# A change to a kernel

A Trainium2 kernel in Tile for eight cores. Each change is traced through the code before it is run; then its result is given, and at the end why.

## The inputs

From the reference program:

~~~python
kernel_name = 'mk_seq_postln_d1_jaxref_r4_8a79c0'
~~~

The reference program's inputs, by name, type and shape, before any split over the cores:

~~~text
L0_attn_hidden_states: bfloat16 [8, 1024, 256]
L0_attn_w_in: bfloat16 [1024, 256]
L0_attn_w_conv: bfloat16 [512, 1, 4]
L0_attn_w_xproj: bfloat16 [96, 512]
L0_attn_w_dt: bfloat16 [512, 64]
L0_attn_b_dt: bfloat16 [512]
L0_attn_A_log: bfloat16 [512, 16]
L0_attn_D: bfloat16 [512]
L0_attn_w_out: bfloat16 [256, 512]
L0_ffn_W_qkv: bfloat16 [256, 768]
L0_ffn_b_qkv: bfloat16 [768]
L0_ffn_W_gate: bfloat16 [256, 8]
L0_ffn_b_gate: bfloat16 [8]
L0_ffn_W_experts: bfloat16 [8, 256, 256]
L0_ffn_b_experts: bfloat16 [8, 256]
~~~

## The kernel

This version passes the check below.

~~~python
from contextlib import ExitStack
from concourse import mybir
AL = mybir.AluOpType
AF = mybir.ActivationFunctionType
AX = mybir.AxisListType
BF = mybir.dt.bfloat16
F32 = mybir.dt.float32
ET = mybir.EngineType
L = 1024
T = 128
NT = L // T
NS = 16
SAFE = 70.0
EPS = 1e-5
def input_shard_spec():
    return {"L0_attn_hidden_states": (("core_a", "core_b", "hbm"), None, None)}
class Threads:
    def __init__(self):
        self.slot = 0
        self.live = []
    def add(self, gen, prio):
        self.live.append([prio, self.slot, gen])
        self.live.sort(key=lambda t: t[0])
    def run(self, budget):
        for t in list(self.live):
            while budget > 0 and t[1] <= self.slot:
                try:
                    wait, cost = next(t[2])
                except StopIteration:
                    self.live.remove(t)
                    break
                t[1] = self.slot + wait
                budget -= cost
        self.slot += 1
def kernel(tc, ins, outs):
    with tc.manual_schedule(engines={ET.PE, ET.Activation, ET.DVE, ET.Pool}):
        body(tc, ins, outs)
def body(tc, ins, outs):
    nc = tc.nc
    out = outs[0]
    V, S, G, PE = nc.vector, nc.scalar, nc.gpsimd, nc.tensor
    x_in = ins["L0_attn_hidden_states"]
    w_in, w_conv = ins["L0_attn_w_in"], ins["L0_attn_w_conv"]
    w_xproj, w_dt, b_dt = ins["L0_attn_w_xproj"], ins["L0_attn_w_dt"], ins["L0_attn_b_dt"]
    A_log, Dp, w_out = ins["L0_attn_A_log"], ins["L0_attn_D"], ins["L0_attn_w_out"]
    W_qkv, b_qkv = ins["L0_ffn_W_qkv"], ins["L0_ffn_b_qkv"]
    W_gate, b_gate = ins["L0_ffn_W_gate"], ins["L0_ffn_b_gate"]
    W_e, b_e = ins["L0_ffn_W_experts"], ins["L0_ffn_b_experts"]
    combd = nc.dram_tensor("combd", [NT, 8 * T], BF)
    cdram = nc.dram_tensor("cdram", [NT, NS * T], BF)
    with ExitStack() as st:
        P1 = st.enter_context(tc.sbuf_pool(name="persist", bufs=1))
        W2 = st.enter_context(tc.sbuf_pool(name="work", bufs=2))
        stm = st.enter_context(ExitStack())
        WM = stm.enter_context(tc.sbuf_pool(name="mamba", bufs=2, side="right"))
        st0 = st.enter_context(ExitStack())
        P0 = st0.enter_context(tc.sbuf_pool(name="startup", bufs=1))
        psA = st.enter_context(tc.psum_pool(name="psA", bufs=2))
        psB = st.enter_context(tc.psum_pool(name="psB", bufs=2))
        psC = st.enter_context(tc.psum_pool(name="psC", bufs=1))
        def big(name="big"):
            return psA.tile([128, 1024], F32, tag="big", name=name)
        def dbxt(name="dbx"):
            return psB.tile([128, 512], F32, tag="dbx", name=name)
        def yt(name="y"):
            return psC.tile([128, 512], F32, tag="y", name=name)
        def pvt(name="pv"):
            return psC.tile([128, 512], F32, tag="pv", name=name)
        wcb = P0.tile([128, 4, 4], BF, name="wcb")
        nc.sync.dma_start(out=wcb[:], in_=w_conv[:, :, :].rearrange("(b p) o k -> p b (o k)", p=128))
        wi = P0.tile([128, 8, 256], BF, name="wi")
        wiv = w_in[:, :].rearrange("(b p) h -> p b h", p=128)
        nc.scalar.dma_start(out=wi[:, 0:4], in_=wiv[:, 0:4])
        xs = P1.tile([128, 8, 256], BF, name="xs")
        xv = x_in[0].rearrange("(b p) h -> p b h", p=128)
        nc.sync.dma_start(out=xs[:, 0:2], in_=xv[:, 0:2])
        alog = P0.tile([128, 4, 16], BF, name="alog")
        nc.scalar.dma_start(out=alog[:], in_=A_log[:, :].rearrange("(b p) n -> p b n", p=128))
        wx = P0.tile([96, 512], BF, name="wx")
        nc.sync.dma_start(out=wx[0:64, :], in_=w_xproj[0:64, :])
        nc.sync.dma_start(out=wx[64:80, :], in_=w_xproj[80:96, :])
        nc.sync.dma_start(out=wx[80:96, :], in_=w_xproj[64:80, :])
        wdt = P0.tile([128, 4, 64], BF, name="wdt")
        nc.sync.dma_start(out=wdt[:], in_=w_dt[:, :].rearrange("(b p) r -> p b r", p=128))
        bdtb = P0.tile([128, 4], BF, name="bdtb")
        db = P0.tile([128, 4], BF, name="db")
        with nc.allow_non_contiguous_dma(reason="small vectors"):
            nc.sync.dma_start(out=bdtb[:], in_=b_dt[:].rearrange("(b p) -> p b", p=128))
            nc.sync.dma_start(out=db[:], in_=Dp[:].rearrange("(b p) -> p b", p=128))
        nc.sync.dma_start(out=xs[:, 2:8], in_=xv[:, 2:8])
        nc.sync.dma_start(out=wi[:, 4:8], in_=wiv[:, 4:8])
        wo = P0.tile([128, 2, 512], BF, name="wo")
        nc.sync.dma_start(out=wo[:], in_=w_out[:, :].rearrange("(b p) d -> p b d", p=128))
        wq = P0.tile([128, 2, 512], BF, name="wq")
        nc.sync.dma_start(out=wq[:], in_=W_qkv[:, 0:512].rearrange("(b p) d -> p b d", p=128))
        wvg = P1.tile([128, 2, 264], BF, name="wvg")
        bvg = P1.tile([1, 264], BF, name="bvg")
        bqk = P0.tile([128, 8], BF, name="bqk")
        ident = P1.tile([128, 128], BF, name="ident")
        V.memset(ident[:], 1.0)
        G.affine_select(out=ident[:], in_=ident[:], pattern=[[-1, 128]], compare_op=AL.is_equal,
                        fill=0.0, base=0, channel_multiplier=1)
        wqk = P1.tile([128, 2, 2, NS, 32], BF, name="wqk")
        V.memset(wqk[:].rearrange("p a b c d -> p (a b c d)").bitcast(F32), 0.0)
        for _ in range(7):
            warm = yt("warm")
            PE.matmul(out=warm[:], lhsT=wqk[:, 0, 0, 0:4, :].rearrange("p a b -> p (a b)"),
                      rhs=wqk[:, 0].rearrange("p a b c -> p (a b c)")[:, 0:512], start=True, stop=True)
        xT = P0.tile([128, 2, L + 4], BF, name="xT")
        V.memset(xT[:, :, 0:3], 0.0)
        V.memset(bqk[:], 0.0)
        neghalf = P1.tile([128, 2], F32, name="neghalf")
        V.memset(neghalf[:], -0.5)
        ones1 = P1.tile([1, 128], BF, name="ones1")
        V.memset(ones1[:], 1.0)
        nc.sync.dma_start(out=wvg[:, :, 0:256], in_=W_qkv[:, 512:768].rearrange("(b p) d -> p b d", p=128))
        bq4 = b_qkv[0:512].rearrange("(qk g s i) -> s i qk g", qk=2, g=4, s=4)
        with nc.allow_non_contiguous_dma(reason="small"):
            nc.sync.dma_start(out=wvg[:, :, 256:264], in_=W_gate[:, :].rearrange("(b p) d -> p b d", p=128))
            for s in range(4):
                for q_ in range(2):
                    nc.sync.dma_start(out=bqk[32 * s:32 * s + 16, 4 * q_:4 * q_ + 4], in_=bq4[s, :, q_, :])
        nc.sync.dma_start(out=bvg[:, 0:256], in_=b_qkv[512:768].unsqueeze(0))
        nc.sync.dma_start(out=bvg[:, 256:264], in_=b_gate[:].unsqueeze(0))
        Apos = P1.tile([128, 4, 16], F32, name="Apos")
        S.activation(out=Apos[:], in_=alog[:], func=AF.Exp)
        Ad = WM.tile([128, 4, NS, 128], BF, name="Ad", bufs=1)
        def make_Ad(b):
            G.affine_select(out=Ad[:, b], in_=Apos[:, b, :].unsqueeze(2).to_broadcast([128, NS, 128]),
                            pattern=[[0, NS], [-1, 128]], compare_op=AL.is_equal, fill=0.0, base=0, channel_multiplier=1)
        make_Ad(0)
        dconv = P0.tile([128, 4, 4, 128], BF, name="dconv")
        for b in range(4):
            V.tensor_tensor(out=dconv[:, b], in0=ident[:].unsqueeze(1).to_broadcast([128, 4, 128]),
                            in1=wcb[:, b, :].unsqueeze(2).to_broadcast([128, 4, 128]), op=AL.mult)
        vaug = P1.tile([128, 8, NS, 32], BF, name="vaug")
        def load_xT(b0, nb):
            ps = big("xTp")
            for hb in range(2):
                for i in range(nb):
                    PE.matmul(out=ps[:, hb * 512 + i * 128: hb * 512 + (i + 1) * 128],
                              lhsT=xs[:, b0 + i, hb * 128:(hb + 1) * 128], rhs=ident[:], start=True, stop=True)
            S.copy(out=xT[:, :, 3 + b0 * 128: 3 + (b0 + nb) * 128],
                   in_=ps[:].rearrange("p (h t) -> p h t", h=2)[:, :, 0:nb * 128])
        load_xT(0, 2)
        wf = P0.tile([128, 4, 2, 4, 128], BF, name="wf")
        for b in range(4):
            ps = big("wfp")
            for hb in range(2):
                PE.matmul(out=ps[:, hb * 512:(hb + 1) * 512], lhsT=wi[:, b, hb * 128:(hb + 1) * 128],
                          rhs=dconv[:, b].rearrange("p k d -> p (k d)"), start=True, stop=True)
            o = wf[:, b].rearrange("p h k d -> p (h k d)")
            if b % 2 == 0:
                V.tensor_scalar(out=o, in0=ps[:], scalar1=0.5, scalar2=None, op0=AL.mult)
            else:
                S.activation(out=o, in_=ps[:], func=AF.Copy, scale=0.5)
        wxT = P1.tile([128, 4, 96], BF, name="wxT")
        ps = dbxt("wxp")
        for b in range(4):
            PE.matmul(out=ps[:, b * 96:(b + 1) * 96], lhsT=wx[:, b * 128:(b + 1) * 128], rhs=ident[0:96, 0:96],
                      start=True, stop=True)
        V.tensor_copy(out=wxT[:].rearrange("p b c -> p (b c)"), in_=ps[:, 0:384])
        wdT = P1.tile([64, 512], BF, name="wdT")
        ps = dbxt("wdp")
        for b in range(4):
            PE.matmul(out=ps[0:64, b * 128:(b + 1) * 128], lhsT=wdt[:, b, :], rhs=ident[:], start=True, stop=True)
        S.copy(out=wdT[:], in_=ps[0:64, 0:512])
        bdt = P1.tile([128, 4], F32, name="bdt")
        dd = P1.tile([128, 4], F32, name="dd")
        ddiag = P1.tile([128, 4, 128], BF, name="ddiag")
        wr = P0.tile([128, 2, 512], BF, name="wr")
        hs = P1.tile([128, 4, L], BF, name="hs")
        gt = P1.tile([128, 4, L], BF, name="gt")
        delta = P1.tile([128, 4, L], BF, name="delta")
        dtT = P1.tile([80, L], BF, name="dtT")
        Btok = P1.tile([128, NT, NS], F32, name="Btok")
        def silu_a(ps, n):
            th = P0.tile([128, 512], F32, tag="th", name="th", bufs=2)
            S.activation(out=th[:, 0:n], in_=ps, func=AF.Tanh)
            return th
        def silu_b(o, th, ps, n):
            V.scalar_tensor_tensor(out=o, in0=th[:, 0:n], scalar=1.0, in1=ps, op0=AL.add, op1=AL.mult)
        def hs_mm(ps, b, t0, n, lo, hi):
            kh = [(k, hb) for k in range(4) for hb in range(2)]
            for i in range(lo, hi):
                k, hb = kh[i]
                PE.matmul(out=ps[:, 0:n], lhsT=wf[:, b, hb, k, :], rhs=xT[:, hb, t0 + k: t0 + k + n],
                          start=(i == 0), stop=(i == 7))
        def g_mm(ps, b, t0, n):
            for hb in range(2):
                PE.matmul(out=ps[:, 0:n], lhsT=wr[:, hb, b * 128:(b + 1) * 128],
                          rhs=xT[:, hb, t0 + 3: t0 + 3 + n], start=(hb == 0), stop=(hb == 1))
        def pre_x(t0, n):
            ps = big("xdbl")
            for b in range(4):
                PE.matmul(out=ps[0:80, 0:n], lhsT=wxT[:, b, 0:80], rhs=hs[:, b, t0:t0 + n], start=(b == 0), stop=(b == 3))
            nb = n // 128
            for i in range(nb):
                tb = t0 // 128 + i
                for b in range(4):
                    PE.matmul(out=ps[:, 512 + i * NS: 512 + (i + 1) * NS], lhsT=hs[:, b, tb * 128:(tb + 1) * 128],
                              rhs=wxT[:, b, 80:96], start=(b == 0), stop=(b == 3))
            S.copy(out=dtT[:, t0:t0 + n], in_=ps[0:80, 0:n])
            V.tensor_copy(out=Btok[:, t0 // 128:t0 // 128 + nb, :],
                          in_=ps[:, 512:512 + nb * NS].rearrange("p (b n) -> p b n", n=NS))
            for c in range(t0 // T, (t0 + n) // T):
                nc.sync.dma_start(out=cdram[c].rearrange("(n t) -> n t", n=NS), in_=dtT[64:80, c * T:(c + 1) * T])
        def pre_d(t0, n, b0):
            ps = big("dtp")
            for i in range(2):
                PE.matmul(out=ps[:, i * 512: i * 512 + n], lhsT=wdT[:, (b0 + i) * 128:(b0 + i + 1) * 128],
                          rhs=dtT[0:64, t0:t0 + n], start=True, stop=True)
            for i in range(2):
                S.activation(out=delta[:, b0 + i, t0:t0 + n], in_=ps[:, i * 512: i * 512 + n], func=AF.Softplus,
                             bias=bdt[:, b0 + i:b0 + i + 1])
        def pre_gen(t0, n, gparts):
            load_xT(t0 // 128, n // 128)
            yield 1, 400
            pend = None
            for b in range(4):
                ps = pvt("inp")
                hs_mm(ps, b, t0, n, 0, 3)
                if pend:
                    pend()
                yield 0, 480
                hs_mm(ps, b, t0, n, 3, 6)
                yield 0, 480
                hs_mm(ps, b, t0, n, 6, 8)
                th = silu_a(ps[:, 0:n], n)
                yield 1, 400
                gs = []
                for t1, m in gparts:
                    pg = big("rsp")
                    g_mm(pg, b, t1, m)
                    tg = silu_a(pg[:, 0:m], m)
                    if not gs:
                        silu_b(hs[:, b, t0:t0 + n], th, ps[:, 0:n], n)
                    gs.append(1)
                    if len(gparts) > 1 and len(gs) == 1:
                        yield 1, 400
                        silu_b(gt[:, b, t1:t1 + m], tg, pg[:, 0:m], m)
                    else:
                        def pend(b=b, t1=t1, m=m, tg=tg, pg=pg):
                            silu_b(gt[:, b, t1:t1 + m], tg, pg[:, 0:m], m)
                yield 1, 400
            pend()
            pre_x(t0, n)
            yield 2, 700
            pre_d(t0, n, 0)
            yield 1, 400
            pre_d(t0, n, 2)
            pre_done.update(range(t0 // T, (t0 + n) // T))
            yield 1, 400
        zl = P1.tile([128, 4, NS], F32, name="zl")
        x1 = P1.tile([128, 8, 256], BF, name="x1")
        x1T = P1.tile([128, 2, L], BF, name="x1T")
        qk = P1.tile([128, 8, L], BF, name="qk")
        lg = P1.tile([128, 8, 8], F32, name="lg")
        comb = P1.tile([128, 8, 8], F32, name="comb")
        combb = P1.tile([128, 8, 8], BF, name="combb")
        woT = P1.tile([128, 4, 256], BF, name="woT")
        bqf = P1.tile([128, 8], F32, name="bqf")
        nm = P1.tile([128, 32], F32, name="nm")
        blkf = P1.tile([128, 4], F32, name="blkf")
        blk = P1.tile([128, 4], BF, name="blk")
        flag = P1.tile([1, 1], mybir.dt.int32, name="flag")
        def defer(n, fn):
            def gen():
                yield n, 0
                fn()
            g_ = gen()
            next(g_)
            th_.live.append([-1, th_.slot + n, g_])
            th_.live.sort(key=lambda t: t[0])
        chunk = {}
        pre_done = {0, 1}
        chunk_ready = set()
        def mprep_gen(j):
            t0 = j * T
            while j not in pre_done:
                yield 1, 0
            cb = WM.tile([128, NS, T], BF, tag="cb", name="cb")
            nc.sync.dma_start(out=cb[:].rearrange("p n t -> p (n t)"),
                              in_=cdram[j].unsqueeze(0).to_broadcast([128, NS * T]))
            Bd = WM.tile([128, NS, 128], BF, tag="Bd", name="Bd")
            G.affine_select(out=Bd[:], in_=Btok[:, j, :].unsqueeze(2).to_broadcast([128, NS, 128]),
                            pattern=[[0, NS], [-1, 128]], compare_op=AL.is_equal, fill=0.0, base=0, channel_multiplier=1)
            u = WM.tile([128, 4, T], BF, tag="u", name="u", bufs=1)
            V.tensor_tensor(out=u[:], in0=delta[:, :, t0:t0 + T], in1=hs[:, :, t0:t0 + T], op=AL.mult)
            uT = WM.tile([128, 512], BF, tag="uT", name="uT")
            chunk[j] = (cb, Bd, uT)
            yield 1, 0
            ps = big("uTp")
            for b in range(4):
                PE.matmul(out=ps[:, b * 128:(b + 1) * 128], lhsT=u[:, b, :], rhs=ident[:], start=True, stop=True)
            S.copy(out=uT[:], in_=ps[:, 0:512])
            chunk_ready.add(j)
            yield 1, 250
        steps = [(j, b) for j in range(NT) for b in range(4)]
        NSTEP = len(steps)
        atile, wtile, ztile, zctile, ytile = {}, {}, {}, {}, {}
        def dA(i, h):
            j, b = steps[i]
            if h == 0:
                atile[i] = WM.tile([128, NS, T], F32, tag="a", name="a", bufs=3)
            ps = big("ad")
            for n in range(8):
                PE.matmul(out=ps[:, n * T:(n + 1) * T], lhsT=Ad[:, b, 8 * h + n, :], rhs=delta[:, b, j * T:(j + 1) * T],
                          start=True, stop=True)
            S.activation(out=atile[i][:, 8 * h:8 * h + 8, :].rearrange("p n t -> p (n t)"), in_=ps[:], func=AF.Exp,
                         scale=-1.0)
        def wmem(i):
            j, b = steps[i]
            a = atile[i]
            if j > 0:
                w = WM.tile([128, NS], BF, tag="w", name="w", bufs=3)
                V.tensor_tensor(out=w[:], in0=a[:, :, 0], in1=zl[:, b, :], op=AL.mult)
                wtile[i] = w
            V.memset(a[:, :, 0:1], 0.0)
        dxt = {}
        def dbx(i, q):
            if i >= NSTEP:
                return
            j, b = steps[i]
            cb, Bd, uT = chunk[j]
            dx = dbxt()
            n0 = 4 * q
            PE.matmul(out=dx[:], lhsT=uT[:, b * 128:(b + 1) * 128],
                      rhs=Bd[:, n0:n0 + 4, :].rearrange("p n t -> p (n t)"), start=True, stop=(j == 0))
            if j > 0:
                PE.matmul(out=dx[:].rearrange("p (n t) -> p n t", n=4)[:, :, 0], lhsT=ident[:],
                          rhs=wtile[i][:, n0:n0 + 4], start=False, stop=True)
            dxt[(i, q)] = dx
        def scan(i, q):
            if q == 0:
                ztile[i] = WM.tile([128, NS, T], BF, tag="z", name="z", bufs=2)
            z, a = ztile[i], atile[i]
            V.tensor_tensor_scan(out=z[:, 4 * q:4 * q + 4, :].rearrange("p n t -> p (n t)"),
                                 data0=a[:, 4 * q:4 * q + 4, :].rearrange("p n t -> p (n t)"),
                                 data1=dxt.pop((i, q))[:], initial=0.0, op0=AL.mult, op1=AL.add)
        def zmul(i, h):
            j, b = steps[i]
            zc = WM.tile([128, 8, T], BF, tag="zc", name="zc", bufs=4)
            G.tensor_tensor(out=zc[:], in0=ztile[i][:, 8 * h:8 * h + 8, :], in1=chunk[j][0][:, 8 * h:8 * h + 8, :], op=AL.mult)
            zctile[(i, h)] = zc
        def ysum(i, h):
            j, b = steps[i]
            if b == 0 and h == 0:
                ytile[j] = yt()
            yp = ytile[j][:, b * T:(b + 1) * T]
            if h == 0:
                PE.matmul(out=yp, lhsT=ddiag[:, b, :], rhs=hs[:, b, j * T:(j + 1) * T], start=True, stop=False)
            zc = zctile.pop((i, h))
            for n in range(8):
                PE.matmul(out=yp, lhsT=ident[:], rhs=zc[:, n, :], start=False, stop=(h == 1 and n == 7))
        def ln_stats(r, tag):
            stt = W2.tile([128, 6], F32, tag="bst" + tag, name="bst")
            mv = W2.tile([128, 2], F32, tag="bmv" + tag, name="bmv")
            rs = W2.tile([128, 1], F32, tag="brs" + tag, name="brs")
            V.bn_stats(out=stt[:], in_=r)
            V.bn_aggr(out=mv[:], in_=stt[:])
            G.tensor_scalar(out=rs[:], in0=mv[:, 1:2], scalar1=EPS, scalar2=1.0, op0=AL.add, op1=AL.mult)
            G.tensor_tensor(out=rs[:], in0=rs[:], in1=neghalf[:, 0:1], op=AL.pow)
            return mv, rs
        posted = set()
        def post_gen(j):
            t0 = j * T
            yg = W2.tile([128, 4, T], BF, tag="yg", name="yg")
            V.tensor_tensor(out=yg[:], in0=ytile[j][:].rearrange("p (b t) -> p b t", b=4), in1=gt[:, :, t0:t0 + T], op=AL.mult)
            yield 1, 0
            po = big("po")
            for b in range(4):
                PE.matmul(out=po[:, 0:256], lhsT=yg[:, b, :], rhs=woT[:, b, :], start=(b == 0), stop=(b == 3))
            yield 1, 430
            r = W2.tile([128, 256], F32, tag="r", name="r")
            V.tensor_tensor(out=r[:], in0=po[:, 0:256], in1=xs[:, j, :], op=AL.add)
            mv, rs = ln_stats(r[:], "a")
            yield 5, 0
            V.tensor_scalar(out=x1[:, j, :], in0=r[:], scalar1=mv[:, 0:1], scalar2=rs[:], op0=AL.subtract, op1=AL.mult)
            yield 1, 0
            ps = big("x1Tp")
            for hb in range(2):
                PE.matmul(out=ps[:, hb * 128: (hb + 1) * 128], lhsT=x1[:, j, hb * 128:(hb + 1) * 128], rhs=ident[:],
                          start=True, stop=True)
            S.copy(out=x1T[:, :, t0:t0 + T], in_=ps[:, 0:256].rearrange("p (h t) -> p h t", h=2))
            yield 2, 150
            for qk_ in range(2):
                ps = big("qkp")
                for g in range(4):
                    for kb in range(2):
                        PE.matmul(out=ps[:, g * T:(g + 1) * T],
                                  lhsT=wqk[:, kb, qk_, 4 * g:4 * g + 4, :].rearrange("p h i -> p (h i)"),
                                  rhs=x1T[:, kb, t0:t0 + T], start=(kb == 0), stop=(kb == 1))
                def addb(ps=ps, qk_=qk_):
                    V.tensor_tensor(out=qk[:, 4 * qk_:4 * qk_ + 4, t0:t0 + T],
                                    in0=ps[:, 0:512].rearrange("p (g t) -> p g t", g=4),
                                    in1=bqf[:, 4 * qk_:4 * qk_ + 4].unsqueeze(2).to_broadcast([128, 4, T]), op=AL.add)
                defer(1, addb)
                yield 1, 430
            ps = big("vp")
            for kb in range(2):
                PE.matmul(out=ps[:, 0:264], lhsT=x1T[:, kb, t0:t0 + T], rhs=wvg[:, kb, :], start=(kb == 0), stop=False)
            PE.matmul(out=ps[:, 0:264], lhsT=ones1[:], rhs=bvg[:], start=False, stop=True)
            S.copy(out=vaug[:, j, :, 0:16], in_=ps[:, 0:256].rearrange("p (h d) -> p h d", h=NS))
            defer(1, lambda: V.tensor_copy(out=lg[:, j, :], in_=ps[:, 256:264]))
            posted.add(j)
            yield 2, 350
            sq = W2.tile([128, 8, T], BF, tag="sq", name="sq", bufs=1)
            G.tensor_tensor(out=sq[:], in0=qk[:, :, t0:t0 + T], in1=qk[:, :, t0:t0 + T], op=AL.mult)
            yield 5, 0
            ps = big("sqn")
            for g in range(8):
                PE.matmul(out=ps[:, 4 * g:4 * g + 4], lhsT=sq[:, g, :], rhs=blk[:], start=True, stop=True)
            yield 1, 100
            if j == 0:
                V.tensor_copy(out=nm[:], in_=ps[:, 0:32])
            else:
                V.tensor_tensor(out=nm[:], in0=nm[:], in1=ps[:, 0:32], op=AL.max)
            if j == NT - 1:
                yield 1, 0
                yield from guard_gen()
        def gate(a, b):
            n = b - a
            sh = [128, n, 8]
            m8 = W2.tile([128, 8, 8], F32, tag="m8", name="m8")[:, 0:n]
            e8 = W2.tile([128, 8, 8], F32, tag="e8", name="e8")[:, 0:n]
            mk = W2.tile([128, 8, 8], F32, tag="mk", name="mk")[:, 0:n]
            s8 = W2.tile([128, 8], F32, tag="s8", name="s8")[:, 0:n]
            for i in range(n):
                V.max(out=m8[:, i, :], in_=lg[:, a + i, :])
            V.tensor_tensor(out=e8, in0=lg[:, a:b, :], in1=m8[:, :, 0:1].to_broadcast(sh), op=AL.subtract)
            S.activation(out=e8, in_=e8, func=AF.Exp)
            yield 2, 0
            V.tensor_reduce(out=s8, in_=e8, op=AL.add, axis=AX.X)
            V.reciprocal(out=s8, in_=s8)
            V.tensor_tensor(out=mk, in0=lg[:, a:b, :], in1=m8[:, :, 1:2].to_broadcast(sh), op=AL.is_ge)
            V.tensor_tensor(out=e8, in0=e8, in1=mk, op=AL.mult)
            V.tensor_tensor(out=comb[:, a:b, :], in0=e8, in1=s8.unsqueeze(2).to_broadcast(sh), op=AL.mult)
            V.tensor_copy(out=combb[:, a:b, :], in_=comb[:, a:b, :])
            yield 1, 0
        acco = None
        late = {}
        pending = []
        adone = {}
        def flush():
            while pending:
                pending.pop(0)()
        def job(g, q0, qn, segs, addn):
            groups, cur, used = [], [], 0
            total = sum(n for _, _, n in segs)
            ng = -(-total // 512)
            size = -(-total // (ng * 128)) * 128
            for kb, qa, n in segs:
                while n:
                    m = min(n, size - used)
                    cur.append((kb, qa, m, used))
                    used += m
                    qa += m
                    n -= m
                    if used == size:
                        groups.append((cur, used))
                        cur, used = [], 0
            if cur:
                groups.append((cur, used))
            lastk, firstk = {}, {}
            for grp, _ in groups:
                for kb, qa, m, off in grp:
                    for c in range(qa, qa + m, 128):
                        firstk.setdefault(c, kb)
                        lastk[c] = kb
            box = {}
            for gi, (grp, used) in enumerate(groups):
                if any(kb == 7 for kb, _, _, _ in grp) and 7 not in posted:
                    flush()
                    yield from wait_post(7)
                pts = []
                for pr in range(2):
                    if pr == 0 and len(pending) >= 2:
                        pending.pop(0)()
                    sc = big("sc")
                    scv = sc[:].rearrange("p (h c) -> p h c", h=2)
                    for kb, qa, m, off in grp:
                        for h in range(2):
                            s = 2 * pr + h
                            PE.matmul(out=scv[:, h, off:off + m],
                                      lhsT=qk[32 * s:32 * s + 32, 4 + g, kb * 128:(kb + 1) * 128],
                                      rhs=qk[32 * s:32 * s + 32, g, qa:qa + m], start=True, stop=True,
                                      tile_position=(32 * s, 0), skip_group_check=True)
                    pt = W2.tile([128, 2, 512], BF, tag="pt", name="pt", bufs=6)
                    S.activation(out=pt[:, :, 0:used], in_=scv[:, :, 0:used], func=AF.Exp, scale=0.25)
                    pts.append(pt)
                    yield 1, 500
                def pvmm(gi=gi, grp=grp, pts=pts):
                    if gi == 0:
                        box["pv"] = yt("pv") if late.get("tail") and late["n"] % 2 else pvt()
                        late["n"] = late.get("n", 0) + 1
                    pv = box["pv"]
                    for kb, qa, m, off in grp:
                        c = 0
                        while c < m:
                            fl = (firstk[qa + c] == kb, lastk[qa + c] == kb)
                            e = c + 128
                            while e < m and (firstk[qa + e] == kb, lastk[qa + e] == kb) == fl:
                                e += 128
                            for s in range(4):
                                PE.matmul(out=pv[32 * s:32 * s + 32, qa + c - q0:qa + e - q0], lhsT=vaug[:, kb, 4 * g + s, :],
                                          rhs=pts[s // 2][:, s % 2, off + c:off + e], start=fl[0],
                                          stop=fl[1], tile_position=(0, 32 * s), skip_group_check=True)
                            c = e
                    def evac():
                        if addn:
                            V.tensor_tensor(out=late["acco"][:, g, q0:q0 + addn], in0=pv[:, 0:addn],
                                            in1=late["acco"][:, g, q0:q0 + addn], op=AL.add)
                        if qn > addn:
                            V.tensor_copy(out=late["acco"][:, g, q0 + addn:q0 + qn], in_=pv[:, addn:qn])
                    if gi == len(groups) - 1:
                        defer(1, evac)
                pending.append(pvmm)
        def stage_jobs(j):
            t = 128 * j
            for part in range(2):
                for g in range(4):
                    if part == 0 and j >= 4:
                        yield ("A", g, 0, 512, [(j, 0, 512)], 512)
                    elif part == 0 and j == 7:
                        pass
                    elif part == 1:
                        q0 = 512 if j >= 4 else 0
                        segs = ([(j, q0, t - q0)] if t > q0 else []) + [(kb, t, 128) for kb in range(j + 1)]
                        yield ("B", g, q0, t + 128 - q0, segs, t - q0)
        def open_late():
            st0.close()
            P9 = st.enter_context(tc.sbuf_pool(name="late", bufs=1))
            late["acco"] = P9.tile([128, 4, L], F32, name="acco")
            late["wex"] = P9.tile([128, 2, 8, 256], BF, name="wex")
            for kb in range(2):
                nc.sync.dma_start(out=late["wex"][:, kb], in_=W_e[:, kb * 128:(kb + 1) * 128, :].rearrange("e p f -> p e f"))
            late["be"] = P9.tile([8, 256], BF, name="be")
            nc.sync.dma_start(out=late["be"][:], in_=b_e[:, :])
            late["accm"] = P9.tile([128, 8, 256], F32, name="accm")
            late["mine"] = P9.tile([128, 8, 256], BF, name="mine")
        def wait_post(j):
            while j not in posted:
                yield 1, 0
        def master():
            yield from pre_gen(256, 384, [(0, 256), (256, 384)])
            yield from pre_gen(640, 384, [(640, 384)])
            open_late()
            yield from wait_post(1)
            for g in range(4):
                yield from job(g, 0, 256, [(0, 0, 256), (1, 0, 256)], 0)
            for j in range(2, 7):
                if j not in posted:
                    flush()
                yield from wait_post(j)
                for _, g, q0, qn, segs, addn in stage_jobs(j):
                    yield from job(g, q0, qn, segs, addn)
            flush()
            while not guarded:
                yield 1, 0
            yield 2, 0
            fallback()
            for g in range(4):
                yield from job(g, 0, 512, [(7, 0, 512)], 512)
            flush()
            defer(2, lambda: adone.update({0: True}))
            for g in range(4):
                yield from job(g, 512, 384, [(7, 512, 384)], 384)
            flush()
            defer(2, lambda: adone.update({1: True}))
            for g in range(4):
                yield from job(g, 896, 128, [(kb, 896, 128) for kb in range(8)], 0)
            flush()
            defer(2, lambda: adone.update({2: True}))
        guarded = []
        def guard_gen():
            nmb = W2.tile([128, 32], BF, tag="nmb", name="nmb", bufs=1)
            V.tensor_scalar(out=nmb[:], in0=nm[:], scalar1=1.02, scalar2=None, op0=AL.mult)
            yield 1, 0
            ps = big("nmT")
            PE.matmul(out=ps[0:32, 0:128], lhsT=nmb[:], rhs=ident[:], start=True, stop=True)
            yield 1, 0
            m32 = W2.tile([32, 1], BF, tag="m32", name="m32", bufs=1)
            V.tensor_reduce(out=m32[:], in_=ps[0:32, 0:128], op=AL.max, axis=AX.X)
            yield 1, 0
            ps = big("nmR")
            PE.matmul(out=ps[0:1, 0:32], lhsT=m32[:], rhs=ident[0:32, 0:32], start=True, stop=True)
            yield 1, 0
            row = W2.tile([1, 32], F32, tag="row", name="row", bufs=1)
            V.tensor_copy(out=row[:], in_=ps[0:1, 0:32])
            V.tensor_tensor(out=row[:, 0:16], in0=row[:, 0:16], in1=row[:, 16:32], op=AL.mult)
            V.tensor_reduce(out=row[:, 16:17], in_=row[:, 0:16], op=AL.max, axis=AX.X)
            V.tensor_scalar(out=row[:, 17:18], in0=row[:, 16:17], scalar1=16.0 * SAFE * SAFE, scalar2=None, op0=AL.is_le)
            V.tensor_copy(out=flag[:], in_=row[:, 17:18])
            guarded.append(1)
            yield 1, 0
        def fallback():
            safe = nc.values_load(flag[0:1, 0:1], min_val=0, max_val=1)
            with tc.If(safe < 1):
                mz = late["PT"].tile([128, 8, 4, 128], BF, name="mz")
                V.memset(mz[:].rearrange("p a b c -> p (a b c)").bitcast(F32), 0.0)
                for qb in range(8):
                    for g in range(4):
                        for s in range(4):
                            sc = big("msc")
                            for h in range(2):
                                PE.matmul(out=sc[:, h * 512:(h + 1) * 512],
                                          lhsT=qk[32 * s:32 * s + 32, g, qb * 128:(qb + 1) * 128],
                                          rhs=qk[32 * s:32 * s + 32, 4 + g, h * 512:(h + 1) * 512], start=True, stop=True,
                                          tile_position=(32 * s, 0), skip_group_check=True)
                            V.tensor_reduce(out=mz[:, qb, g, 32 * s + 16:32 * s + 17], in_=sc[:], op=AL.max, axis=AX.X)
                for qb in range(8):
                    for g in range(4):
                        ps = big("mT")
                        PE.matmul(out=ps[:, 0:128], lhsT=mz[:, qb, g, :], rhs=ident[:], start=True, stop=True)
                        V.tensor_tensor(out=qk[:, g, qb * 128:(qb + 1) * 128], in0=qk[:, g, qb * 128:(qb + 1) * 128],
                                        in1=ps[:, 0:128], op=AL.subtract)
                for g in range(4):
                    for q0, qn in ((0, 512), (512, 384)):
                        pv = pvt("pv")
                        for kb in range(7):
                            for pr in range(2):
                                sc = big("sc")
                                for h in range(2):
                                    s = 2 * pr + h
                                    PE.matmul(out=sc[:, h * 512:h * 512 + qn],
                                              lhsT=qk[32 * s:32 * s + 32, 4 + g, kb * 128:(kb + 1) * 128],
                                              rhs=qk[32 * s:32 * s + 32, g, q0:q0 + qn], start=True, stop=True,
                                              tile_position=(32 * s, 0), skip_group_check=True)
                                pt = W2.tile([128, 2, 512], BF, tag="pt", name="pt", bufs=6)
                                S.activation(out=pt[:, :, 0:qn], in_=sc[:].rearrange("p (h c) -> p h c", h=2)[:, :, 0:qn],
                                             func=AF.Exp, scale=0.25)
                                for h in range(2):
                                    s = 2 * pr + h
                                    PE.matmul(out=pv[32 * s:32 * s + 32, 0:qn], lhsT=vaug[:, kb, 4 * g + s, :],
                                              rhs=pt[:, h, 0:qn], start=(kb == 0), stop=(kb == 6),
                                              tile_position=(0, 32 * s), skip_group_check=True)
                        V.tensor_copy(out=late["acco"][:, g, q0:q0 + qn], in_=pv[:, 0:qn])
        def weights_gen():
            ps = big("wrp")
            for hb in range(2):
                for b in range(4):
                    PE.matmul(out=ps[:, hb * 512 + b * 128: hb * 512 + (b + 1) * 128],
                              lhsT=wi[:, 4 + b, hb * 128:(hb + 1) * 128], rhs=ident[:], start=True, stop=True)
            S.activation(out=wr[:].rearrange("p h d -> p (h d)"), in_=ps[:], func=AF.Copy, scale=0.5)
            yield 4, 430
            ps = big("wop")
            for b in range(4):
                for i in range(2):
                    PE.matmul(out=ps[:, b * 256 + i * 128: b * 256 + (i + 1) * 128], lhsT=wo[:, i, b * 128:(b + 1) * 128],
                              rhs=ident[:], start=True, stop=True)
            S.copy(out=woT[:].rearrange("p b c -> p (b c)"), in_=ps[:])
            yield 2, 430
            for kb in range(2):
                V.tensor_copy(out=wqk[:, kb, :, :, 0:16], in_=wq[:, kb, :].rearrange("p (a h i) -> p a h i", a=2, h=NS))
            yield 1, 0
            ind = P0.tile([128, 1], F32, name="ind")
            V.tensor_reduce(out=ind[:], in_=ident[:].rearrange("p (s i) -> p i s", s=4)[:, 16, :], op=AL.add, axis=AX.X)
            V.tensor_reduce(out=blkf[:], in_=ident[:].rearrange("p (s i) -> p s i", s=4), op=AL.add, axis=AX.X)
            V.tensor_copy(out=blk[:], in_=blkf[:])
            V.tensor_copy(out=bqf[:], in_=bqk[:])
            V.tensor_scalar(out=bqf[:, 4:8], in0=bqf[:, 4:8], scalar1=ind[:], scalar2=None, op0=AL.add)
            yield 1, 0
        pend = None
        for b in range(4):
            ps = big("inp")
            hs_mm(ps, b, 0, 256, 0, 8)
            th = silu_a(ps[:, 0:256], 256)
            if pend:
                pend()
            def pend(b=b, th=th, ps=ps):
                silu_b(hs[:, b, 0:256], th, ps[:, 0:256], 256)
        pend()
        V.tensor_copy(out=bdt[:], in_=bdtb[:])
        pre_x(0, 256)
        pre_d(0, 256, 0)
        pre_d(0, 256, 2)
        make_Ad(1)
        for _ in mprep_gen(0):
            pass
        dA(0, 0)
        dA(0, 1)
        dA(1, 0)
        dA(1, 1)
        wmem(0)
        dbx(0, 0)
        dbx(0, 1)
        V.tensor_copy(out=dd[:], in_=db[:])
        for b in range(4):
            V.tensor_scalar(out=ddiag[:, b, :], in0=ident[:], scalar1=dd[:, b:b + 1], scalar2=None, op0=AL.mult)
        V.memset(vaug[:].rearrange("p a b c -> p (a b c)").bitcast(F32), 0.0)
        V.memset(vaug[:, :, :, 16:17], 1.0)
        make_Ad(2)
        make_Ad(3)
        th_ = Threads()
        th_.add(weights_gen(), 0)
        th_.add(mprep_gen(1), 1)
        th_.add(master(), 9)
        for i in range(NSTEP):
            for q in range(4):
                if q in (0, 2) and i + 2 < NSTEP:
                    dA(i + 2, q // 2)
                if q == 1 and i + 1 < NSTEP:
                    wmem(i + 1)
                scan(i, q)
                if q == 1:
                    zmul(i, 0)
                    if i >= 1:
                        ysum(i - 1, 0)
                if q == 3:
                    if steps[i][0] < NT - 1:
                        V.tensor_copy(out=zl[:, steps[i][1], :], in_=ztile[i][:, :, T - 1])
                    zmul(i, 1)
                    if i >= 1:
                        ysum(i - 1, 1)
                        if steps[i][1] == 0:
                            th_.add(post_gen(steps[i][0] - 1), 2)
                if q == 1 and steps[i][1] == 1 and 1 <= steps[i][0] < NT - 1:
                    th_.add(mprep_gen(steps[i][0] + 1), 0)
                th_.run(900 if i < 7 else BUDGET)
                if q == 2 and steps[i][1] == 3 and i + 1 < NSTEP:
                    while steps[i + 1][0] not in chunk_ready:
                        th_.run(BUDGET)
                dbx(*((i, q + 2) if q < 2 else (i + 1, q - 2)))
        stm_tiles = None
        ysum(NSTEP - 1, 0)
        ysum(NSTEP - 1, 1)
        def moe_prep(tb):
            cT = PT.tile([8, 128], BF, tag="cT", name="cT", bufs=2)
            pc = dbxt("combT")
            PE.matmul(out=pc[0:8, 0:128], lhsT=combb[:, tb, :], rhs=ident[:], start=True, stop=True)
            yield 1, 0
            V.tensor_copy(out=cT[:], in_=pc[0:8, 0:128])
            nc.sync.dma_start(out=combd[tb].rearrange("(e t) -> e t", e=8), in_=cT[:])
            cB = PT.tile([128, 8, T], BF, tag="cB", name="cB", bufs=2)
            nc.sync.dma_start(out=cB[:].rearrange("p e t -> p (e t)"), in_=combd[tb].unsqueeze(0).to_broadcast([128, 8 * T]))
            xe = PT.tile([128, 2, 8, T], BF, tag="xe", name="xe", bufs=2)
            for hb in range(2):
                G.tensor_tensor(out=xe[:, hb], in0=cB[:],
                                in1=x1T[:, hb, tb * T:(tb + 1) * T].unsqueeze(1).to_broadcast([128, 8, T]), op=AL.mult)
            mprep[tb] = (cT, xe)
            yield 1, 0
        mprep = {}
        def moe_gen(tb):
            cT, xe = mprep.pop(tb)
            ps = dbxt("moep")
            PE.matmul(out=ps[:, 0:256], lhsT=cT[:], rhs=late["be"][:], start=True, stop=False)
            for i in range(16):
                hb, e = divmod(i, 8)
                PE.matmul(out=ps[:, 0:256], lhsT=xe[:, hb, e, :], rhs=late["wex"][:, hb, e, :], start=False, stop=(i == 15))
                if i % 4 == 3:
                    late["moe"] = True
                    yield 1, 0
            V.tensor_tensor(out=late["accm"][:, tb, :], in0=ps[:, 0:256], in1=x1[:, tb, :], op=AL.add)
        def fin_gen(a, b):
            n = b - a
            ab = PT.tile([128, n, 4, T], BF, name=f"ab{a}")
            r = PT.tile([128, n, 256], F32, name=f"r{a}")
            st6 = PT.tile([128, n, 6], F32, name=f"st{a}")
            mv = PT.tile([128, n, 2], F32, name=f"mv{a}")
            rs = PT.tile([128, n], F32, name=f"rs{a}")
            rc = PT.tile([128, n, NS], F32, name=f"rc{a}")
            for i in range(n):
                V.tensor_copy(out=ab[:, i], in_=late["acco"][:, :, (a + i) * T:(a + i + 1) * T])
            yield 2, 0
            for i in range(n):
                ps = dbxt("ftp")
                for g in range(4):
                    PE.matmul(out=ps[:, g * 128:(g + 1) * 128], lhsT=ab[:, i, g, :], rhs=ident[:], start=True, stop=True)
                yield 1, 0
                pv4 = ps[:].rearrange("p (h c) -> p h c", c=32)
                V.reciprocal(out=rc[:, i], in_=pv4[:, :, 16])
                V.tensor_tensor(out=r[:, i].rearrange("p (h d) -> p h d", d=16), in0=pv4[:, :, 0:16],
                                in1=rc[:, i].unsqueeze(2).to_broadcast([128, NS, 16]), op=AL.mult)
            while moed[0] < b:
                yield 1, 0
            V.tensor_tensor(out=r[:], in0=r[:], in1=late["accm"][:, a:b, :], op=AL.add)
            for i in range(n):
                V.bn_stats(out=st6[:, i], in_=r[:, i])
            for i in range(n):
                V.bn_aggr(out=mv[:, i], in_=st6[:, i])
            G.tensor_scalar(out=rs[:], in0=mv[:, :, 1], scalar1=EPS, scalar2=1.0, op0=AL.add, op1=AL.mult)
            G.tensor_tensor(out=rs[:], in0=rs[:], in1=neghalf[:, 0:1].to_broadcast([128, n]), op=AL.pow)
            yield 2, 0
            for i in range(n):
                V.tensor_scalar(out=late["mine"][:, a + i, :], in0=r[:, i], scalar1=mv[:, i, 0:1], scalar2=rs[:, i:i + 1],
                                op0=AL.subtract, op1=AL.mult)
        moed = [0]
        pieces = [(0, 4), (4, 7), (7, 8)]
        stm.close()
        PT = st.enter_context(tc.sbuf_pool(name="recv", bufs=1, side="right"))
        late["PT"] = PT
        every = [PT.tile([128, 8, (b - a) * 256], BF, name=f"every{q}") for q, (a, b) in enumerate(pieces)]
        with tc.collective(replica_groups=[list(range(8))], shared_outs=[e[:] for e in every], sems=len(pieces)) as cc:
            def send(q):
                a, b = pieces[q]
                cc.remote_dma_broadcast_einops(every[q][:], late["mine"][:, a:b].rearrange("p i c -> p (i c)"),
                                               remote_sem=cc.sems[q], repeat="R p f -> S p R f")
            late["tail"] = True
            def fin_thread():
                for q, (a, b) in enumerate(pieces):
                    while q not in adone:
                        yield 1, 0
                    yield from fin_gen(a, b)
                    send(q)
                    yield 1, 0
            def moe_thread():
                yield from gate(0, 7)
                for tb in range(2):
                    yield from moe_prep(tb)
                yield 4, 0
                for tb in range(NT):
                    yield from moe_gen(tb)
                    moed[0] = tb + 1
                    if tb + 2 == 7:
                        while 7 not in posted:
                            yield 1, 0
                        yield 2, 0
                        yield from gate(7, 8)
                    if tb + 2 < NT:
                        yield from moe_prep(tb + 2)
                    yield 1, 0
            th_.add(post_gen(7), 1)
            th_.add(moe_thread(), 10)
            th_.add(fin_thread(), 11)
            while th_.live:
                late["moe"] = False
                th_.run(1000)
                if not late["moe"] and 2 not in adone:
                    wps = dbxt("warm")
                    for _ in range(1):
                        PE.matmul(out=wps[:], lhsT=ident[:], rhs=wqk[:, 0].rearrange("p a b c -> p (a b c)")[:, 0:512],
                                  start=True, stop=True)
            for q in range(len(pieces)):
                cc.wait_inc(cc.sems[q], 16, acquire=[every[q][:]])
        ov = out[:, :, :].rearrange("r (b p) h -> p r b h", p=128)
        for q, (a, b) in enumerate(pieces):
            for tb in range(a, b):
                nc.sync.dma_start(
                    out=ov[:, :, tb, :], in_=every[q][:, :, (tb - a) * 256:(tb - a + 1) * 256])
BUDGET = 500
~~~

## The check

Each version is built for the chip and then run in the instruction-level simulator with its race detector on. The run must end, and the outputs must be finite and agree with the reference within bounds. A version can fail by a data race, a semaphore race, a deadlock, NaN or inf, wrong values, a read of memory that it has not written, or a refusal by the build. The simulator fills memory that was never written with NaN and refuses most reads of bytes that still belong to an earlier tile. Tile gives a tile its slot at its first write; tiles of one tag take their slots in the order in which the code first writes them, while other ready work may be reordered; a deadlock over slots is found when the kernel is built.

## Change 1, to the kernel above

~~~diff
--- before.py
+++ after.py
@@ -11,6 +11,7 @@
 NT = L // T
 NS = 16
 SAFE = 70.0
+EARLY = 2
 EPS = 1e-5
 def input_shard_spec():
     return {"L0_attn_hidden_states": (("core_a", "core_b", "hbm"), None, None)}
@@ -316,7 +317,8 @@
                 w = WM.tile([128, NS], BF, tag="w", name="w", bufs=3)
                 V.tensor_tensor(out=w[:], in0=a[:, :, 0], in1=zl[:, b, :], op=AL.mult)
                 wtile[i] = w
-            V.memset(a[:, :, 0:1], 0.0)
+        def wzero(i):
+            V.memset(atile[i][:, :, 0:1], 0.0)
         dxt = {}
         def dbx(i, q):
             if i >= NSTEP:
@@ -365,6 +367,7 @@
         posted = set()
         def post_gen(j):
             t0 = j * T
+            yield 1, 0
             yg = W2.tile([128, 4, T], BF, tag="yg", name="yg")
             V.tensor_tensor(out=yg[:], in0=ytile[j][:].rearrange("p (b t) -> p b t", b=4), in1=gt[:, :, t0:t0 + T], op=AL.mult)
             yield 1, 0
@@ -375,7 +378,7 @@
             r = W2.tile([128, 256], F32, tag="r", name="r")
             V.tensor_tensor(out=r[:], in0=po[:, 0:256], in1=xs[:, j, :], op=AL.add)
             mv, rs = ln_stats(r[:], "a")
-            yield 5, 0
+            yield (5 if j < NT - 1 else 2), 0
             V.tensor_scalar(out=x1[:, j, :], in0=r[:], scalar1=mv[:, 0:1], scalar2=rs[:], op0=AL.subtract, op1=AL.mult)
             yield 1, 0
             ps = big("x1Tp")
@@ -406,8 +409,8 @@
             posted.add(j)
             yield 2, 350
             sq = W2.tile([128, 8, T], BF, tag="sq", name="sq", bufs=1)
-            G.tensor_tensor(out=sq[:], in0=qk[:, :, t0:t0 + T], in1=qk[:, :, t0:t0 + T], op=AL.mult)
-            yield 5, 0
+            S.activation(out=sq[:], in_=qk[:, :, t0:t0 + T], func=AF.Square)
+            yield 2, 0
             ps = big("sqn")
             for g in range(8):
                 PE.matmul(out=ps[:, 4 * g:4 * g + 4], lhsT=sq[:, g, :], rhs=blk[:], start=True, stop=True)
@@ -417,7 +420,6 @@
             else:
                 V.tensor_tensor(out=nm[:], in0=nm[:], in1=ps[:, 0:32], op=AL.max)
             if j == NT - 1:
-                yield 1, 0
                 yield from guard_gen()
         def gate(a, b):
             n = b - a
@@ -553,19 +555,25 @@
                 if j not in posted:
                     flush()
                 yield from wait_post(j)
-                for _, g, q0, qn, segs, addn in stage_jobs(j):
-                    yield from job(g, q0, qn, segs, addn)
+                for part, g, q0, qn, segs, addn in stage_jobs(j):
+                    if j < 6 or part == "A" or g < EARLY:
+                        yield from job(g, q0, qn, segs, addn)
             flush()
+            late["hold"] = True
             while not guarded:
                 yield 1, 0
-            yield 2, 0
+            yield 1, 0
             fallback()
+            late["hold"] = False
             for g in range(4):
                 yield from job(g, 0, 512, [(7, 0, 512)], 512)
             flush()
             defer(2, lambda: adone.update({0: True}))
             for g in range(4):
-                yield from job(g, 512, 384, [(7, 512, 384)], 384)
+                if g < EARLY:
+                    yield from job(g, 512, 384, [(7, 512, 384)], 384)
+                else:
+                    yield from job(g, 512, 384, [(kb, 768, 128) for kb in range(8)] + [(6, 512, 256), (7, 512, 256)], 256)
             flush()
             defer(2, lambda: adone.update({1: True}))
             for g in range(4):
@@ -616,9 +624,9 @@
                         V.tensor_tensor(out=qk[:, g, qb * 128:(qb + 1) * 128], in0=qk[:, g, qb * 128:(qb + 1) * 128],
                                         in1=ps[:, 0:128], op=AL.subtract)
                 for g in range(4):
-                    for q0, qn in ((0, 512), (512, 384)):
+                    for q0, qn, nk in ((0, 512, 7), (512, 384, 7) if g < EARLY else (512, 256, 6)):
                         pv = pvt("pv")
-                        for kb in range(7):
+                        for kb in range(nk):
                             for pr in range(2):
                                 sc = big("sc")
                                 for h in range(2):
@@ -633,7 +641,7 @@
                                 for h in range(2):
                                     s = 2 * pr + h
                                     PE.matmul(out=pv[32 * s:32 * s + 32, 0:qn], lhsT=vaug[:, kb, 4 * g + s, :],
-                                              rhs=pt[:, h, 0:qn], start=(kb == 0), stop=(kb == 6),
+                                              rhs=pt[:, h, 0:qn], start=(kb == 0), stop=(kb == nk - 1),
                                               tile_position=(0, 32 * s), skip_group_check=True)
                         V.tensor_copy(out=late["acco"][:, g, q0:q0 + qn], in_=pv[:, 0:qn])
         def weights_gen():
@@ -683,6 +691,7 @@
         dA(1, 0)
         dA(1, 1)
         wmem(0)
+        wzero(0)
         dbx(0, 0)
         dbx(0, 1)
         V.tensor_copy(out=dd[:], in_=db[:])
@@ -702,14 +711,16 @@
                     dA(i + 2, q // 2)
                 if q == 1 and i + 1 < NSTEP:
                     wmem(i + 1)
+                if q == 2 and i + 1 < NSTEP:
+                    wzero(i + 1)
                 scan(i, q)
+                if q == 0 and i >= 1 and steps[i - 1][0] < NT - 1:
+                    V.tensor_copy(out=zl[:, steps[i - 1][1], :], in_=ztile[i - 1][:, :, T - 1])
                 if q == 1:
                     zmul(i, 0)
                     if i >= 1:
                         ysum(i - 1, 0)
                 if q == 3:
-                    if steps[i][0] < NT - 1:
-                        V.tensor_copy(out=zl[:, steps[i][1], :], in_=ztile[i][:, :, T - 1])
                     zmul(i, 1)
                     if i >= 1:
                         ysum(i - 1, 1)
@@ -735,6 +746,8 @@
             cB = PT.tile([128, 8, T], BF, tag="cB", name="cB", bufs=2)
             nc.sync.dma_start(out=cB[:].rearrange("p e t -> p (e t)"), in_=combd[tb].unsqueeze(0).to_broadcast([128, 8 * T]))
             xe = PT.tile([128, 2, 8, T], BF, tag="xe", name="xe", bufs=2)
+            while late.get("hold"):
+                yield 1, 0
             for hb in range(2):
                 G.tensor_tensor(out=xe[:, hb], in0=cB[:],
                                 in1=x1T[:, hb, tb * T:(tb + 1) * T].unsqueeze(1).to_broadcast([128, 8, T]), op=AL.mult)
@@ -824,13 +837,7 @@
             th_.add(moe_thread(), 10)
             th_.add(fin_thread(), 11)
             while th_.live:
-                late["moe"] = False
                 th_.run(1000)
-                if not late["moe"] and 2 not in adone:
-                    wps = dbxt("warm")
-                    for _ in range(1):
-                        PE.matmul(out=wps[:], lhsT=ident[:], rhs=wqk[:, 0].rearrange("p a b c -> p (a b c)")[:, 0:512],
-                                  start=True, stop=True)
             for q in range(len(pieces)):
                 cc.wait_inc(cc.sems[q], 16, acquire=[every[q][:]])
         ov = out[:, :, :].rearrange("r (b p) h -> p r b h", p=128)
~~~

### Trace

1. Hunks in order.
 - `EARLY = 2` is a new constant.
 - `wmem` loses its memset to `wzero` (fp32 `a` tiles, column 0).
 - `post_gen` gains a first `yield 1, 0`. Its `yield 5, 0` becomes 2 for j=7 only. `sq` moves from Pool to `S.activation(... Square)` with wait 2. One yield before `guard_gen` goes.
 - `master`: stage 6 part B runs for g<2 only, `hold` is set around the guard, the wait before `fallback` is 1, and g>=2 get a merged job over columns 512..895.
 - `fallback`: key count `nk` per range.
 - Main loop: `wzero(i+1)` at q==2; the `zl` copy moves from (i, q 3) to (i+1, q 0).
 - `moe_prep` polls `hold` before `xe`.
 - The tail loop loses its warm matmuls (tag "dbx").

2. `wzero`. Is column 0 read before it is zeroed, and zeroed before the scan? `wmem(i+1)` reads `a[:, :, 0]` at (i, q 1), `wzero(i+1)` writes at (i, q 2), and `scan(i+1, 0)` reads at (i+1, q 0). All are VectorE in program order with Tile's dependencies. Step 0 has its own `wzero(0)` before the loop.

3. `zl`. `wmem(i+1)` at (i, q 1) wants column b from step i-3, and that copy is now at (i-2, q 0). For i+1=4: step 0's copy is at step 1, the read at step 3. For i+1=28: step 24's copy is at step 25, the read at step 27. `z` has 2 slots: at (i, q 0) tiles i-1 and i are live, and the copy of i-1 precedes `scan(i+1, 0)`, which reuses its slot.

4. Merged job, g=2,3: total 8*128+512=1536, ng=3, size 512. The groups are kb 0-3 at column 768, kb 4-7 at 768, then (6,512,256),(7,512,256). In `pv`, columns 256:384 start at kb 0 and end at kb 7. Only then does kb 6 start columns 0:256. The Trainium skill's PSUM page says that a starting matmul clears the written bits of the whole bank on the 32-partition quadrants that it writes, not its data; columns 256:384 are complete by then, and kb 7 adds onto kb 6's freshly set bits. `evac` adds 256 columns to `acco` 512:768, which holds keys 0..5 from stages 4 and 5, and copies 768:896. Every key is counted once. `fallback` with (512,256,6) matches that split, and the conditional binds to the second tuple only.

5. `fallback` after wait 1: does the last `evac` still precede it? `flush` calls `defer(1, evac)` with priority -1. On the next slot that entry runs before `master` at 9. Closed by `self.live.sort` on priority.

6. Square on ScalarE: `qk` and `sq` are both bf16 in SBUF, [128, 8, 128]. The operand is legal, and the deferred `addb` runs two slots before it.

7. Slots of `post_gen(j)`, added at slot s (b==0, q 3, run in the same slot): yield at s, `yg` s+1, po s+2, `r` s+3, `x1` s+8, `x1T` s+9, qk s+11 and s+12, then `vp` with `posted.add` at s+13. The copy into `lg` is `defer(1, ...)`, so s+14. Before the change these two were s+12 and s+13.

8. "y" has one bank. Is `ytile[j]` read before the next chunk's `yt()`? `yg` is at (b==1, q 0) and `ysum` allocates at (b==1, q 1). Budget at s+1: an earlier post costs at most 100 of 500, so `yg` is issued in time.

9. Tail: `post_gen(7)` now yields at the first tail slot, so `pvmm` could take `yt("pv")` ahead of `yg`. With s=19+16j, `posted` for 1..5 falls at 48, 64, 80, 96, 112. `master` does one `pr` per slot: stage 2 at 64..79, stage 3 at 80..95, stage 4 at 96..119, stage 5 A at 120..127. At slot 128 it pops stage 5 A g=2, whose count is 4+4+4+8+2=22. That is even, so `pvt()`. The odd one comes at 130, after `yg` at 129. No cycle.

10. `post_gen(6)` in the tail: s is at i=28, q 3, slot 115. The main loop makes 12 further runs, up to i=31 q 3, slot 127; the `chunk_ready` loop cannot run for i=31. So s+13=128 is the first `th_.run(1000)` of the tail, and the `lg[:, 6, :]` copy is issued at slot 129. In the old count it was issued at 128 with priority -1, ahead of everything.

11. Does anything read `lg[:, 6, :]` in slot 128? `th_.add(moe_thread(), 10)` precedes that run, and `moe_thread` opens with `yield from gate(0, 7)`, which has no wait on `posted`. Budget: `post_gen(7)` costs 0, `post_gen(6)` 350, `master` at most 500 because its job yields `1, 500`. 150 is left, so `while budget > 0` lets `moe_thread` run. `gate` then issues `V.max(out=m8[:, i, :], in_=lg[:, a + i, :])` for i=0..6.

12. Who wrote `lg[:, 6, :]` before that? `lg` is a "persist" tile, and its only writer is `V.tensor_copy(out=lg[:, j, :], in_=ps[:, 256:264])` for that j. No memset covers it. The i=6 `V.max` and the subtract over `lg[:, 0:7, :]` therefore stand ahead of the copy in VectorE's program order, and Tile sees only a write after a read. The bytes are unwritten on every schedule, since the order is fixed by the trace.

13. Remaining places. `hold` is set and cleared by `master`, and `guarded` comes from `post_gen(7)`, which does not wait on the MoE thread, so the poll ends. `gate(7, 8)` yields 2 after `posted` has 7, so its copy precedes it. The warm matmuls had no reader. "big" tiles read late by VectorE (po at s+2 with `r` after a `dA` at s+3) wait on VectorE work that needs only earlier matmuls.

14. Weighing: the certain fault is `gate(0, 7)` reading token block 6 of `lg` one slot before it is written. The simulator holds NaN there, which would also spread through `comb` into the outputs, but the unwritten read is met first. The forecast is a failure by reading memory never written, with NaN as its other face.

Verdict before the run: it reads memory that it has not written, or goes out of bounds (chance of passing: 5 in 100).

### Result

The version read memory that it had not written, or went out of bounds.

~~~text
concourse.bass_interp.WorkerFailure: Worker process crashed during simulation: 1 (exit code 1), 2 (exit code 1), 3 (exit code 1), 4 (exit code 1), 5 (exit code 1), 6 (exit code 1), 7 (exit code 1), 8 (exit code 1)
Worker 1 raised RuntimeError: Attempt to read data for sbuf tensor lg_242 (id: 44) accessed memory that's uninitialized
(The other workers' errors are in this exception's `raised`, and on stderr.)
~~~

## Trying a fix

Steps 10 to 12 found it: the message's uninitialized `lg_242` is the tile `lg`, whose block 6 `gate(0, 7)` reads in slot 128, ahead of the copy due in slot 129. The added first yield of `post_gen` set it off; `moe_thread` must wait for that copy.

~~~diff
--- before.py
+++ after.py
@@ -819,4 +819,7 @@
                     yield 1, 0
             def moe_thread():
+                while 6 not in posted:
+                    yield 1, 0
+                yield 1, 0
                 yield from gate(0, 7)
                 for tb in range(2):
~~~

`posted` gains 6 in slot 128, so the gate moves to 129, where the deferred copy has priority -1 and runs before `moe_thread` at 10. Blocks 0 to 5 are older, and `gate(7, 8)` already waits. The new risk is the changed interleaving of "dbx" tiles between the MoE and final threads, or a fault in the merged job or `hold` that the crash hid. No tile is added and `post_gen(6)` needs nothing from the MoE thread, so a pass is likely. Chance of passing: 87 in 100.

The patched version passed the check.

The run confirms that with the poll and the extra yield the check meets no unwritten read; no chip ran the patched version. The patch cures the fault: `gate(0, 7)` now rests on `posted` and on the slot after it. It keeps every line of the change and gives up one slot of `moe_thread`'s head start, in which blocks 0 to 5 wait though only block 6 needs it. The run tested no hunk of the change alone.

## Why change 1 failed

The rule is in the code: `lg[:, j, :]` has one writer, a copy deferred by one slot, so a reader of block j has to start after j is in `posted` and one slot more. Before the change `gate(0, 7)` tested nothing either; only the timing and priority -1 put block 6's copy first.

On a chip (not run) the failing version's issue order would compute block 6's expert weights from stale SBUF bytes.

The trace in hindsight. The forecast was right, with the right cause. Steps 10 to 12 decided it, and they hold. Recounting agrees on 22 earlier jobs before stage 5 A g=2, on 1536 columns in three groups of 512 for the merged job, and on `posted` at 48, 64, 80, 96 and 112. Step 9 takes for granted, uncounted, that both `pre_gen` runs end early enough for stage 2 to start at 64; the finding does not depend on it: chunk 7 is ready only after both `pre_gen` runs have ended, so by slot 128 `master` is past them, and from its jobs on it costs at most 500 in a slot. The failing run settles only the `lg` read. The patched version's pass, with every other edit kept, settles for the check the doubts over `zl`, `wzero`, the merged job and slots together, not one by one.

To carry over. When a yield is added to a hand-slotted producer thread, recount the slot of each deferred write against every consumer that starts at a fixed point without testing a readiness set, here `gate(0, 7)` against the copy into `lg`.
